# Splitting the last output half-tile into two quarter-width parts, and regrouping the vector program's tail loops

A Trainium2 kernel in raw Bass for eight cores, reviewed for correctness before it was run.

## The reference

~~~python
import numpy as np
import jax
import jax.numpy as jnp
def _softmax(x, axis=-1):
    return jax.nn.softmax(x, axis=axis)
def _gelu(x):
    return jax.nn.gelu(x, approximate=True)
def _silu(x):
    return jax.nn.silu(x)
def _sigmoid(x):
    return jax.nn.sigmoid(x)
def _layernorm(x, axis=-1, eps=1e-5):
    m = jnp.mean(x, axis=axis, keepdims=True)
    v = jnp.var(x, axis=axis, keepdims=True)
    return (x - m) / jnp.sqrt(v + eps)
def _scatter_add(tgt, idx, src, axis=0):
    return tgt.at[idx].add(src)
def _segment_sum(src, seg, n):
    return jax.ops.segment_sum(src, seg, n)
kernel_name = 'mk_seq_preln_d1_jaxref_1024_51de8e'
def setup_inputs(seed: int = 0):
    np.random.seed(seed)
    _w = jnp.asarray
    def _L0_attn_setup():
        import jax, jax.numpy as jnp
        import numpy as np
        B, T, D = (1, 2048, 1024)
        H = 16
        HD = D // H
        WINDOW = 128
        NEG = -10000000000.0
        def _mask(t):
            i = jnp.arange(t)[:, None]
            j = jnp.arange(t)[None, :]
            return ((j <= i) & (j >= i - WINDOW)).astype(jnp.float32)
        def _genetic_fitness(g):
            t = g.shape[2]
            dot = jnp.einsum('bhid,bhjd->bhij', g, g)
            nrm = jnp.linalg.norm(g, axis=-1)
            corr = dot / (nrm[..., :, None] * nrm[..., None, :] + 1e-08)
            corr = jnp.nan_to_num(corr, nan=0.0, posinf=1.0, neginf=-1.0)
            m = _mask(t)[None, None]
            corr = corr * m
            corr = (corr + 1.0) / 2.0
            gene_means = jnp.mean(corr, axis=3)
            denom = gene_means + 0.5
            sum_inv = jnp.sum(1.0 / denom, axis=2, keepdims=True)
            gene_fitness = 1.0 / (denom * sum_inv)
            weighted = corr * gene_fitness[..., None]
            masked = weighted * m + (1.0 - m) * NEG
            return jax.nn.softmax(masked, axis=-1)
        key = jax.random.key(seed)
        ks = jax.random.split(key, 7)
        s = 1.0 / np.sqrt(D)
        return {'x': jax.random.normal(ks[0], (B, T, D), jnp.float32), 'Wg': jax.random.normal(ks[1], (D, D), jnp.float32) * s, 'bg': jax.random.normal(ks[2], (D,), jnp.float32) * 0.01, 'Wv': jax.random.normal(ks[3], (D, D), jnp.float32) * s, 'bv': jax.random.normal(ks[4], (D,), jnp.float32) * 0.01, 'Wo': jax.random.normal(ks[5], (D, D), jnp.float32) * s, 'bo': jax.random.normal(ks[6], (D,), jnp.float32) * 0.01}
    _L0_attn_in = _L0_attn_setup()
    def _L0_ffn_setup():
        import jax, jax.numpy as jnp
        import numpy as np
        import math
        BETA = 0.9
        THRESHOLD = 1.0
        NUM_STEPS = 5
        ALPHA = 2.0
        @jax.custom_vjp
        def spike_fn(u):
            return (u > 0).astype(u.dtype)
        def _spike_fwd(u):
            return (spike_fn(u), u)
        def _spike_bwd(u, g):
            s = jnp.pi / 2.0 * ALPHA * u
            return (g * (ALPHA / 2.0) / (1.0 + s * s),)
        spike_fn.defvjp(_spike_fwd, _spike_bwd)
        key = jax.random.key(seed)
        k1, k2, k3 = jax.random.split(key, 3)
        n_embd = 1024
        x = jax.random.normal(k1, (4, 2048, n_embd), dtype=jnp.float32)
        W_fc = jax.random.normal(k2, (4 * n_embd, n_embd), dtype=jnp.float32) / math.sqrt(n_embd)
        W_proj = jax.random.normal(k3, (n_embd, 4 * n_embd), dtype=jnp.float32) / math.sqrt(4 * n_embd)
        return {'x': x, 'W_fc': W_fc, 'W_proj': W_proj}
    _L0_ffn_in = _L0_ffn_setup()
    _d = {
        "L0_attn_x": _L0_attn_in["x"],
        "L0_attn_Wg": _L0_attn_in["Wg"],
        "L0_attn_bg": _L0_attn_in["bg"],
        "L0_attn_Wv": _L0_attn_in["Wv"],
        "L0_attn_bv": _L0_attn_in["bv"],
        "L0_attn_Wo": _L0_attn_in["Wo"],
        "L0_attn_bo": _L0_attn_in["bo"],
        "L0_ffn_W_fc": _L0_ffn_in["W_fc"],
        "L0_ffn_W_proj": _L0_ffn_in["W_proj"],
    }
    _x0 = _d["L0_attn_x"]
    _d["L0_attn_x"] = jax.random.normal(jax.random.fold_in(jax.random.key(seed), 1), (8, 2048, 1024), dtype=_x0.dtype)
    del _x0
    return _d
def reference(L0_attn_x, L0_attn_Wg, L0_attn_bg, L0_attn_Wv, L0_attn_bv, L0_attn_Wo, L0_attn_bo, L0_ffn_W_fc, L0_ffn_W_proj):
    def _L0_attn_ref(x, Wg, bg, Wv, bv, Wo, bo):
        import jax, jax.numpy as jnp
        import numpy as np
        B, T, D = (1, 2048, 1024)
        H = 16
        HD = D // H
        WINDOW = 128
        NEG = -10000000000.0
        def _mask(t):
            i = jnp.arange(t)[:, None]
            j = jnp.arange(t)[None, :]
            return ((j <= i) & (j >= i - WINDOW)).astype(jnp.float32)
        def _genetic_fitness(g):
            t = g.shape[2]
            dot = jnp.einsum('bhid,bhjd->bhij', g, g)
            nrm = jnp.linalg.norm(g, axis=-1)
            corr = dot / (nrm[..., :, None] * nrm[..., None, :] + 1e-08)
            corr = jnp.nan_to_num(corr, nan=0.0, posinf=1.0, neginf=-1.0)
            m = _mask(t)[None, None]
            corr = corr * m
            corr = (corr + 1.0) / 2.0
            gene_means = jnp.mean(corr, axis=3)
            denom = gene_means + 0.5
            sum_inv = jnp.sum(1.0 / denom, axis=2, keepdims=True)
            gene_fitness = 1.0 / (denom * sum_inv)
            weighted = corr * gene_fitness[..., None]
            masked = weighted * m + (1.0 - m) * NEG
            return jax.nn.softmax(masked, axis=-1)
        b, t, d = x.shape
        g = x @ Wg.T + bg
        v = x @ Wv.T + bv
        g = g.reshape(b, t, H, HD).transpose(0, 2, 1, 3)
        v = v.reshape(b, t, H, HD).transpose(0, 2, 1, 3)
        attn = _genetic_fitness(g)
        out = jnp.einsum('bhij,bhjd->bhid', attn, v)
        out = out.transpose(0, 2, 1, 3).reshape(b, t, d)
        return out @ Wo.T + bo
    def _L0_ffn_ref(x, W_fc, W_proj):
        import jax, jax.numpy as jnp
        import numpy as np
        import math
        BETA = 0.9
        THRESHOLD = 1.0
        NUM_STEPS = 5
        ALPHA = 2.0
        @jax.custom_vjp
        def spike_fn(u):
            return (u > 0).astype(u.dtype)
        def _spike_fwd(u):
            return (spike_fn(u), u)
        def _spike_bwd(u, g):
            s = jnp.pi / 2.0 * ALPHA * u
            return (g * (ALPHA / 2.0) / (1.0 + s * s),)
        spike_fn.defvjp(_spike_fwd, _spike_bwd)
        h = jnp.square(jax.nn.relu(jnp.einsum('bsd,fd->bsf', x, W_fc)))
        y = jnp.einsum('bsf,df->bsd', h, W_proj)
        def step(mem, _):
            reset = jax.lax.stop_gradient(spike_fn(mem - THRESHOLD))
            mem_new = BETA * mem + y - reset * THRESHOLD
            spk = spike_fn(mem_new - THRESHOLD)
            return (mem_new, spk)
        mem0 = jnp.zeros_like(y)
        _, spks = jax.lax.scan(step, mem0, None, length=NUM_STEPS)
        return jnp.sum(spks, axis=0) / NUM_STEPS
    x = L0_attn_x
    x = x + _L0_attn_ref(_layernorm(x, axis=-1), L0_attn_Wg, L0_attn_bg, L0_attn_Wv, L0_attn_bv, L0_attn_Wo, L0_attn_bo)
    x = x + _L0_ffn_ref(_layernorm(x, axis=-1), L0_ffn_W_fc, L0_ffn_W_proj)
    return x
~~~

## The kernel before

This version passed the check below.

Parts that the change does not touch are left out, as marked.

~~~python
import contextlib
import numpy as np
import ml_dtypes
import concourse.bass as bass
import concourse.mybir as mybir
F32 = mybir.dt.float32
BF16 = mybir.dt.bfloat16
AF = mybir.ActivationFunctionType
ALU = mybir.AluOpType
AX = mybir.AxisListType.X
T, D, H, HD, FF = 2048, 1024, 16, 64, 4096
NT = T // 128
NC = D // 128
NF = FF // 128
BLK = 12288
NX = 7
ND = 32
BETA, THRESHOLD, NUM_STEPS = 0.9, 1.0, 5
CONST_VALS = [0.0, 1.0, 1e-8, 1e-5]
def spike_count(y):
    one, beta = np.float32(THRESHOLD), np.float32(BETA)
    mem, n = np.float32(0.0), 0
# ... lines 23 to 39 left out
def build_core():
    nc = bass.Bass("TRN2", target_bir_lowering=False)
    xin = nc.dram_tensor("xin", [T, D], F32, kind="ExternalInput")
    wgT = nc.dram_tensor("wgT", [D, D], F32, kind="ExternalInput")
    wvT = nc.dram_tensor("wvT", [D, D], F32, kind="ExternalInput")
    woT = nc.dram_tensor("woT", [D, D], F32, kind="ExternalInput")
    wfcT = nc.dram_tensor("wfcT", [D, FF], F32, kind="ExternalInput")
    wprojT = nc.dram_tensor("wprojT", [FF, D], F32, kind="ExternalInput")
    bgo = nc.dram_tensor("bgo", [2, D], F32, kind="ExternalInput")
    bvp = nc.dram_tensor("bvp", [128, NC], F32, kind="ExternalInput")
    identb = nc.dram_tensor("identb", [128, 128], BF16, kind="ExternalInput")
    onesf = nc.dram_tensor("onesf", [128, 128], F32, kind="ExternalInput")
    onesb = nc.dram_tensor("onesb", [128, 64], BF16, kind="ExternalInput")
    w64 = nc.dram_tensor("w64", [128, 128], BF16, kind="ExternalInput")
    band = nc.dram_tensor("band", [128, 1024], BF16, kind="ExternalInput")
    constsI = nc.dram_tensor("constsI", [128, 4], F32, kind="ExternalInput")
    out = nc.dram_tensor("out", [T, D], F32, kind="ExternalOutput")
    x2d = nc.dram_tensor("x2d", [T, D], F32)
    xtd = nc.dram_tensor("xtd", [NT, 128, D], BF16)
    es = contextlib.ExitStack()
    def sem(name):
        return es.enter_context(nc.semaphore("sem_" + name))
    KB = 1024
# ... lines 63 to 115 left out
    w += 4 * KB
    xnT = [at(f"xnT{i if i < 2 else i + 2}", w + 2 * KB * i, 1024, BF16) for i in range(5)]
    xnT = xnT[:2] + xnTc + xnT[2:]
    w += 10 * KB
# ... lines 120 to 139 left out
    x2.append(x2c)
    x2r = [at(f"x2r{i}", w + 4 * KB * i, 1024, F32) for i in range(2)]
    w += 8 * KB
    rec = at("rec", w + 2 * KB, 512, F32)
    x2n = at("x2n", w + 4 * KB, 1024, BF16)
    xt2 = [at(f"xt2{i}", w + 6 * KB * i, 1024, BF16) for i in range(2)]
    ob = [at(f"ob{i}", w + 2 * KB * i, 512, F32) for i in range(3)]
    cnt = [at(f"cnt{i}", w + 6 * KB + KB * i, 512, BF16) for i in range(2)]
    w += 8 * KB
    xT2a = at("xT2a", w, 4096, BF16)
    xT2 = [xT2a, xT2b]
    esb = contextlib.ExitStack()
    psT = [esb.enter_context(nc.psum_tensor(f"psT{i}", [128, 1024], BF16)) for i in range(2)]
    esb.close()
    ps = es.enter_context(nc.psum_tensor("ps", [128, 4096], F32))
    def bank(k, n=1):
        return ps[:, 512 * k:512 * (k + n)]
    SB = [6, 2]
    FB = [6, 7, 2, 3]
    YB = [4, 0]
# ... lines 160 to 190 left out
    s_F, s_r, s_h = sem("F"), sem("r"), sem("h")
    s_pj, s_y, s_c, s_o = sem("pj"), sem("y"), sem("c"), sem("o")
    s_x2r = [sem("x2r0"), sem("x2r1")]
    s_out = [sem(f"out{i}") for i in range(3)]
    for i, v in enumerate(CONST_VALS):
        nc.const_aps.register(F32, v, con_sb[:, i:i + 1])
    CST = [(onesb_sb, onesb), (bvp_sb, bvp), (w64_sb, w64)]
    N_CST = 16 * (1 + len(CST))
    TH = spike_thresholds()
# ... lines 200 to 205 left out
    def turned(t, second):
        a = BLK * (t // 4) + (4096 if second else 0)
        return R1[:, a:a + 4096].rearrange("p (c q) -> p c q", c=NC)[
            :, :, 128 * (t % 4):128 * (t % 4) + 128]
# ... lines 210 to 216 left out
    def wfc(k, f):
        src, kk = (wfcA, k) if k < 4 else (wfcB, k - 4)
        return src[:, 4096 * kk + 128 * f:4096 * kk + 128 * f + 128]
    def wproj(f, nh):
        for src, f0, f1 in ((wpA, 0, 8), (wpB, 8, 20), (wpC, 20, 28), (wpD, 28, 32)):
            if f0 <= f < f1:
                return src[:, 1024 * (f - f0) + 512 * nh:1024 * (f - f0) + 512 * nh + 512]
    def hid(f):
        return hA[:, 512 * f:512 * f + 512] if f < 24 else hB[:, 512 * (f - 24):512 * (f - 23)]
    def scores(u):
        ap = bank(SB[u % 2], 2).rearrange("p (a k) -> p a k", a=2)
        return ap[:, :, 128:512] if u < 8 else ap
    def shares(tensor, u):
        ap = tensor[:].rearrange("p (a k) -> p a k", a=2)
        return ap[:, :, 128:512] if u < 8 else ap
    def x_tile(t):
        return xe[t - 2] if 2 <= t < 6 else xa[t % 2]
    def wait_x(engine, t):
        if 2 <= t < 6:
            engine.wait_ge(s_xe[t - 2], 16)
        else:
            engine.wait_ge(s_x[t % 2], 16 * (t // 2 + 1 if t < 2 else t // 2 - 1))
    def gene_bank(t, nh):
        return (1, 4)[nh] if t == 1 else 2 + nh
    def gene_count(t, nh):
        return {(0, 0): 1, (1, 0): 2, (0, 1): 3}.get((t, nh), 2 * t + nh + 1)
    V_ORDER = [(v, 0) for v in range(4)] + [(v, 1) for v in range(4)] + \
        [(v, nh) for v in range(4, NT - 3) for nh in range(2)]
    V_BEHIND = [0, 0, 0, 2, 3, 2, 1, 2, 2, 1, 2, 2, 1, 2, 2, 2]
    V_UNTIL = [sum(V_BEHIND[:t + 1]) for t in range(NT)]
    def values_at(t):
        return range(V_UNTIL[t] - V_BEHIND[t], V_UNTIL[t])
    def v_done(v):
        return V_ORDER.index((v, 1)) + 1
    def value_bank(i):
        return 4 + i % 2
    def wait_turned(engine, t, second):
        if second:
            engine.wait_ge(s_tg2[t % 2], 16 * (t // 2 + 1))
        else:
            engine.wait_ge(s_tg[t % 3], 16 * (t // 3 + 1))
    X2_AT = [tt % 3 for tt in range(12)] + [0, 1, 0, 1]
    def x2_stores(tt):
        return 16 * X2_AT[:tt + 1].count(X2_AT[tt])
    NB = 2 * (NT - 1) + 9 + 1
    def o_chunk(d):
        return d - 5 if 0 <= d - 5 < 2 * NT else None
    def x2_chunk(d):
        return d - 6 if 0 <= d - 6 < 2 * NT else None
    def at_step(d, first):
        return (d - first) // 2 if d >= first and (d - first) % 2 == 0 and \
            (d - first) // 2 < NT else None
    def early_f(d):
        return [2 * (d - ND), 2 * (d - ND) + 1] if d >= ND else []
    N_EARLY = 2 * (NB - ND)
    def sync_program(sp):
        sp.dma_start(out=xa[0][:], in_=xin[0:128, :]).then_inc(s_x[0], 16)
        sp.dma_start(out=con_sb[:], in_=constsI[:]).then_inc(s_con, 16)
        sp.dma_start(out=ident_sb[:], in_=identb[:]).then_inc(s_id, 16)
        sp.dma_start(out=bgB[0:1, :], in_=bgo[0:1, :]).then_inc(s_bg, 16)
        sp.dma_start(out=onesf_sb[:], in_=onesf[:]).then_inc(s_bg, 16)
        sp.dma_start(out=xa[1][:], in_=xin[128:256, :]).then_inc(s_x[1], 16)
        sp.wait_ge(s_wg[0], 16)
        sp.dma_start(out=xe[0][:], in_=xin[256:384, :]).then_inc(s_xe[0], 16)
        sp.dma_start(out=band_sb[:, 0:256], in_=band[:, 0:256]).then_inc(s_bd, 16)
        sp.wait_ge(s_wg[1], 16)
        sp.dma_start(out=xe[1][:], in_=xin[384:512, :]).then_inc(s_xe[1], 16)
        def load_x(t):
            sp.wait_ge(s_xn, t - 1)
            sp.dma_start(out=x_tile(t)[:], in_=xin[128 * t:128 * (t + 1), :]
                         ).then_inc(s_xe[t - 2] if t < 6 else s_x[t % 2], 16)
        load_x(4)
        for t in range(2, NT + 2):
            if t < 5:
                load_x(t + 3)
            elif 5 < t < NT - 2:
                load_x(t + 2)
            if t == 6:
                sp.dma_start(out=band_sb[:, 256:1024], in_=band[:, 256:1024]).then_inc(s_cst, 16)
                for dst, src in CST:
                    sp.dma_start(out=dst[:], in_=src[:]).then_inc(s_cst, 16)
            if t == 8:
                sp.dma_start(out=bo_sb[:], in_=bass.AP(bgo, D, [[0, 128], [1, D]])
                             ).then_inc(s_bo, 16)
            if 2 <= t <= NT + 1:
                q = t - 2
                sp.wait_ge(s_gh, q + 1)
                sp.dma_start_transpose(out=turned(q, False), in_=ghat[q % 3][:]
                                       ).then_inc(s_tg[q % 3], 16)
# ... lines 306 to 318 left out
        def load_xT2(b):
            for i in range(2):
                sp.wait_ge(s_xst[i], 16 * 2 * b)
            if b >= 2:
                sp.wait_ge(s_F, NF * (b - 1))
            sp.dma_start(out=xT2[b % 2][:].rearrange("p (t k) -> p t k", t=4),
                         in_=xtd[4 * b:4 * b + 4, :, :].rearrange("t p k -> p t k")
                         ).then_inc(s_xT2[b], 16)
        def load_x2r(tt):
            if tt >= 2:
                sp.wait_ge(s_o, 2 * tt - 2)
            sp.wait_ge(s_x2st[X2_AT[tt]], x2_stores(tt))
            sp.dma_start(out=x2r[tt % 2][:], in_=x2d[128 * tt:128 * (tt + 1), :]
                         ).then_inc(s_x2r[tt % 2], 16)
        def store_xt(tt):
            sp.wait_ge(s_xt2, tt + 1)
            sp.dma_start(out=xtd[tt, :, :], in_=xt2[tt % 2][:]).then_inc(s_xst[tt % 2], 16)
        sp.wait_ge(s_V, 2 * NT - 4)
        sp.wait_ge(s_inv, NT)
        for t in range(NT - 3, NT):
            wait_turned(sp, t, False)
        for t in range(NT - 2, NT):
            wait_turned(sp, t, True)
        load_xr(0)
        load_xr(1)
        for tt in range(NT):
            sp.wait_ge(s_x2, 2 * tt + 2)
            if tt + 2 < NT:
                load_xr(tt + 2)
            sp.dma_start(out=x2d[128 * tt:128 * (tt + 1), :], in_=x2[X2_AT[tt]][:]
                         ).then_inc(s_x2st[X2_AT[tt]], 16)
            if tt - 1 >= 4:
                store_xt(tt - 1)
        store_xt(NT - 1)
        load_xT2(1)
        sp.wait_ge(s_x2n, NT)
        for tt in range(11, NT):
            sp.wait_ge(s_x2st[X2_AT[tt]], x2_stores(tt))
        load_x2r(0)
        load_x2r(1)
        for tt in range(NT):
            if tt % 4 == 0 and tt // 4 + 2 < 4:
                load_xT2(tt // 4 + 2)
            for nh in range(2):
                n = 2 * tt + nh
                sp.wait_ge(s_o, n + 1)
                sp.dma_start(out=out[128 * tt:128 * (tt + 1), 512 * nh:512 * nh + 512],
                             in_=ob[n % 3][:]).then_inc(s_out[n % 3], 16)
            if tt + 2 < NT:
                load_x2r(tt + 2)
        for i in range(3):
            sp.wait_ge(s_out[i], 16 * len(range(i, 2 * NT, 3)))
    def gpsimd_program(gp):
        def load_cols(dst, src, nh, s):
            gp.dma_start(out=dst[:].rearrange("p (c d) -> p c d", c=NC)[:, :, 512 * nh:512 * nh + 512],
                         in_=src[:].rearrange("(c p) d -> p c d", p=128)[:, :, 512 * nh:512 * nh + 512]
                         ).then_inc(s, 16)
        for nh in range(2):
            load_cols(wg_sb, wgT, nh, s_wg[nh])
        gp.wait_ge(s_wg[1], 16)
        load_cols(wv_sb, wvT, 0, s_wv[0])
        gp.wait_ge(s_bd, 16)
        wait_x(gp, 3)
        wait_x(gp, 4)
        load_cols(wv_sb, wvT, 1, s_wv[1])
        def load_wfc(k):
            dst = wfcA[:, 4096 * k:4096 * (k + 1)] if k < 4 else wfcB[:, 4096 * (k - 4):4096 * (k - 3)]
            gp.dma_start(out=dst, in_=wfcT[128 * k:128 * (k + 1), :]).then_inc(s_wfc, 16)
        for t in range(NT):
            if t == NT - 1:
                gp.wait_ge(s_G, 2 * NT)
                load_wfc(0)
                load_wfc(1)
            if 5 <= t < 13:
                c = t - 5
                gp.dma_start(out=wo_sb[:, 1024 * c:1024 * c + 1024],
                             in_=woT[128 * c:128 * c + 128, :]).then_inc(s_wo, 16)
            gp.wait_ge(s_inv, t + 1)
            gp.wait_ge(s_gh, min(t + 2, NT))
            if t >= 2:
                wait_turned(gp, t - 2, True)
            gp.tensor_tensor(heads(gh2[t % 2][:]), heads(ghat[t % 3][:]),
                             by_head(inv_sb, H * t, 256), ALU.mult).then_inc(s_g2, 1)
        gp.wait_ge(s_PV, 4)
        gp.wait_ge(s_Vh, 4)
# ... lines 404 to 424 left out
    def tensor_program(te):
        def turn(dst, src):
            for c in range(NC):
                mm = te.transpose(dst[:, 128 * c:128 * c + 128], src[:, 128 * c:128 * c + 128],
                                  ident_sb[:])
            return mm
        def turn_x(t):
            te.wait_ge(s_xn, t + 1)
# ... lines 433 to 435 left out
        def value_half(v, nh, at_bank):
            for k in range(NC):
                mm = te.matmul(bank(at_bank), xnT[v % NX][:, 128 * k:128 * k + 128],
                               wv_sb[:, 1024 * k + 512 * nh:1024 * k + 512 * nh + 512],
                               start=(k == 0), stop=(k == NC - 1))
            return mm
        def values(i):
            v, nh = V_ORDER[i]
# ... lines 444 to 450 left out
        def last_values(v, nh):
# ... lines 452 to 455 left out
            elif v == NT - 1:
                te.wait_ge(s_vh, nh + 1)
            value_half(v, nh, nh).then_inc(s_Vh if v >= NT - 2 else s_V, 1)
        def genes(t, nh):
            if nh == 0:
# ... lines 461 to 469 left out
            for k in range(NC):
                mm = te.matmul(bank(gene_bank(t, nh)), xnT[t % NX][:, 128 * k:128 * k + 128],
                               wg_sb[:, 1024 * k + 512 * nh:1024 * k + 512 * nh + 512],
                               start=(k == 0), stop=(k == NC - 1))
            mm.then_inc(s_G, 1)
        def window(q):
            te.wait_ge(s_gh, q + 1)
            if q == 0:
                te.wait_ge(s_bs, 1)
            for nh in range(2):
                if q > 0:
                    te.wait_ge(s_pw, 2 * q - 1 + nh)
                    te.matmul(bank(6 + nh), bandm[:, 0:128],
                              ghat[(q - 1) % 3][:, 512 * nh:512 * nh + 512],
                              start=True, stop=False)
                te.matmul(bank(6 + nh), bandm[:, 128:256],
                          ghat[q % 3][:, 512 * nh:512 * nh + 512],
                          start=(q == 0), stop=True).then_inc(s_W, 1)
# ... lines 488 to 490 left out
        for nh in range(2):
            mm = te.matmul(bank(4 + nh), onesf_sb[0:1, :], bgB[0:1, 512 * nh:512 * nh + 512],
                           start=True, stop=True)
        mm.then_inc(s_bm, 1)
        def constant_row(nh):
            if nh == 0:
# ... lines 497 to 499 left out
            for c in range(NC):
                mm = te.matmul(bank(nh), bvrep[:, 128 * c:128 * c + 128],
                               wo_sb[:, 1024 * c + 512 * nh:1024 * c + 512 * nh + 512],
                               start=(c == 0), stop=(c == NC - 1))
            mm.then_inc(s_cm, 1)
        genes(0, 0)
        turn_x(1)
# ... lines 507 to 551 left out
        def score(u):
# ... lines 553 to 566 left out
            if qa > 0:
                for a in range(2):
                    te.matmul(bank(b0 + a)[:, 0:128], gT(qa - 1, p, 64 * a), g2T(qa, p, 64 * a),
                              start=True, stop=True)
            for a in range(2):
                te.matmul(bank(b0 + a)[:, 128:384], gT(qa, p, 64 * a), g2T(qa, p, 64 * a, 2),
                          start=True, stop=True)
            for a in range(2):
                mm = te.matmul(bank(b0 + a)[:, 384:512], gT(qa + 1, p, 64 * a),
                               g2T(qa + 1, p, 64 * a), start=True, stop=True)
            mm.then_inc(s_S, 1)
        def weigh(d, what, dst, s):
            for k in range(2):
# ... lines 580 to 596 left out
                for a in range(2):
                    mm = te.matmul(dst[64 * a:64 * a + 64, c0 + 128:c0 + 256], lhs(qa + 1, a),
                                   e[:, 512 * a + 384:512 * a + 512], start=False, stop=True,
                                   tile_position=(0, 64 * a))
            mm.then_inc(s, 1)
        def first_matrix(F):
            b, f = F // NF, F % NF
            if F == 0:
                te.wait_ge(s_wfc, 16 * NC)
            if f == 0:
                if b == 0:
                    te.wait_ge(s_xt2, 4)
                else:
                    te.wait_ge(s_xT2[b], 16)
            if F >= 4:
                te.wait_ge(s_r, F - 3)
            elif F == 0:
                te.wait_ge(s_e, 2 * ND)
            for k in range(NC):
                if b == 0:
                    rhs = xT2a[:, 512 * k:512 * k + 512]
                else:
                    rhs = xT2[b % 2][:].rearrange("p (t k q) -> p t k q", t=4, k=NC)[:, :, k, :]
                mm = te.matmul(bank(FB[F % 4]), wfc(k, f), rhs, start=(k == 0),
                               stop=(k == NC - 1))
            mm.then_inc(s_F, 1)
        def second_matrix(b):
            for tti in range(4):
                tt = 4 * b + tti
                y0 = YB[tt % 2]
                if tt == 0:
                    te.wait_ge(s_pv, ND)
                    te.wait_ge(s_ln, ND)
                if tt == 1:
                    te.wait_ge(s_x2, 2 * NT)
                    te.wait_ge(s_xt2, NT)
                if tt >= 2:
                    te.wait_ge(s_y, 2 * tt - 2)
                order = [(f, nh) for f in range(NF) for nh in range(2)]
                if tt == NT - 1:
                    order = [(f, nh) for nh in range(2) for f in range(NF)]
                for f, nh in order:
                    if tti == 0 and nh == 0:
                        te.wait_ge(s_h, NF * b + f + 1)
                    if tt == 0 and nh == 0 and f in (0, 8, 20, 28):
                        te.wait_ge(s_wp[(0, 8, 20, 28).index(f)], 16)
                    mm = te.matmul(bank(y0 + nh), hid(f)[:, 128 * tti:128 * tti + 128],
                                   wproj(f, nh), start=(f == 0), stop=(f == NF - 1))
                    if f == NF - 1:
                        mm.then_inc(s_pj, 1)
        score(0)
        score(1)
        last_values(NT - 3, 1)
        for d in range(NB):
            oc = o_chunk(d)
            if oc is not None:
                tt, nh = oc // 2, oc % 2
                g = tt // 2
                te.wait_ge(s_pv, 4 * (g + 1))
                if tt > 0:
                    te.wait_ge(s_x2, 2 * tt - 1 + nh)
                else:
                    te.wait_ge(s_ch, 2)
                    te.wait_ge(s_vh, 3 + nh)
                if nh == 1 and tt >= 2:
                    te.wait_ge(s_xt2, tt - 1)
                te.matmul(bank(nh), w64_sb[:], cvh[:, 512 * nh:512 * nh + 512], start=True,
                          stop=False)
                for c in range(NC):
                    mm = te.matmul(bank(nh),
                                   pvT[g % 2][:, 256 * c + 128 * (tt % 2):256 * c + 128 * (tt % 2) + 128],
                                   wo_sb[:, 1024 * c + 512 * nh:1024 * c + 512 * nh + 512],
                                   start=False, stop=(c == NC - 1))
                mm.then_inc(s_O, 1)
            if d < ND and 2 * d + 2 < 2 * ND:
                score(2 * d + 2)
            tt = at_step(d, 9)
            if tt is not None:
                te.wait_ge(s_x2n, tt + 1)
                te.wait_ge(s_x2, min(2 * NT, 2 * tt + 4))
                turn(psT[1], x2n).then_inc(s_t2, 1)
            if d < ND:
# ... lines 679 to 683 left out
                if d > 0:
                    te.wait_ge(s_ln, d)
                else:
                    te.wait_ge(s_vev, 2 * NT - 6)
                if d == 1:
                    te.wait_ge(s_vev, 2 * NT - 4)
                weigh(d, "ones", bank(5), s_den)
                if d > 0:
                    te.wait_ge(s_pv, d)
                weigh(d, "v", bank(4), s_PV)
            for f in early_f(d):
                first_matrix(f)
        for b in range(4):
            for f in range(NF):
                if b > 0 or f >= N_EARLY:
                    first_matrix(NF * b + f)
            second_matrix(b)
    def vector_program(ve):
# ... lines 702 to 711 left out
        def shift(t):
            m = mv[:, 2 * (t % 4):2 * (t % 4) + 1]
            ve.wait_ge(s_rs, t + 1)
            ve.scalar_tensor_tensor(m, m, -1.0, rstd[:, t % 4:t % 4 + 1], ALU.mult, ALU.mult
                                    ).then_inc(s_nm, 1)
        stats(0)
# ... lines 718 to 720 left out
        def added(t, nh):
            ve.wait_ge(s_G, gene_count(t, nh))
            if t >= 2:
                ve.wait_ge(s_sq, t - 1)
                ve.wait_ge(s_gh, t - 1)
            ve.tensor_tensor(g_sb[t % 2][:, 512 * nh:512 * nh + 512], bank(gene_bank(t, nh)),
                             bgB[:, 512 * nh:512 * nh + 512], ALU.add).then_inc(s_g, 1)
        def lengths(t):
            ve.wait_ge(s_sq, t + 1)
            ve.tensor_reduce(ssq[:, 16 * (t % 2):16 * (t % 2) + 16], heads(gsq[:]), AX, ALU.add
                             ).then_inc(s_ssq, 1)
        def unit_genes(t):
# ... lines 733 to 737 left out
            ve.tensor_tensor(heads(ghat[t % 3][:]), heads(g_sb[t % 2][:]),
                             by_head(rq, 16 * (t % 2), 32), ALU.mult).then_inc(s_gh, 1)
        def products(q):
            for nh in range(2):
                ve.wait_ge(s_W, 2 * q + nh + 1)
                ve.wait_ge(s_ge, q)
                ve.tensor_tensor(prod[:, 512 * nh:512 * nh + 512], bank(6 + nh),
                                 ghat[q % 3][:, 512 * nh:512 * nh + 512], ALU.mult
                                 ).then_inc(s_pw, 1)
        def summed(q):
            ve.wait_ge(s_pw, 2 * q + 2)
            if q >= 2:
                ve.wait_ge(s_inv, q - 1)
            ve.tensor_reduce(gene[:, 16 * (q % 2):16 * (q % 2) + 16], heads(prod[:]), AX, ALU.add
                             ).then_inc(s_ge, 1)
        ve.wait_ge(s_bb, 1)
# ... lines 754 to 762 left out
        ve.wait_ge(s_bd, 16)
        ve.tensor_scalar(bandm[:], band_sb[:, 0:256], 1.0 / (2 * T), None, ALU.mult
                         ).then_inc(s_bs, 1)
        unit_genes(0)
# ... lines 767 to 811 left out
        for nh in range(2):
            ve.wait_ge(s_cm, nh + 1)
            if nh == 0:
                ve.wait_ge(s_V, v_done(NT - 5))
            ve.tensor_tensor(cvec[:, 512 * nh:512 * nh + 512], bank(nh),
                             bo_sb[:, 512 * nh:512 * nh + 512], ALU.add).then_inc(s_cv, 1)
        ve.wait_ge(s_is, 1)
        ve.tensor_reduce(isum[:], ps[:, 512 * 6:512 * 6 + 256].rearrange("p (t h) -> p h t", h=H),
                         AX, ALU.add).then_inc(s_sm, 1)
        ve.wait_ge(s_sm, 1)
        ve.reciprocal(irec[:], isum[:]).then_inc(s_sm, 1)
        ve.wait_ge(s_sm, 2)
        for a in range(2):
            ve.tensor_scalar(scale2[64 * a:64 * a + 64, :],
                             irec[64 * a:64 * a + 64, :].rearrange("p (c a) -> p a c", a=2)[:, a, :],
                             0.5, None, ALU.mult).then_inc(s_sm, 1)
        ve.wait_ge(s_sm, 4)
        def scaled(u):
            g, p = u // 8, u % 8
            if g % 2 == 0 and u < 2 * ND:
# ... lines 832 to 834 left out
                a = BLK * (g // 2) + 512 * p
                ve.tensor_scalar(R1[:, a:a + 512], R1[:, a:a + 512], scale2[:, p:p + 1], None,
                                 ALU.mult).then_inc(s_scl, 1)
        for u in range(4):
            scaled(u)
        def masked(u):
            ve.wait_ge(s_e, u + 1)
            e = shares(e_sb[u % 4], u)
            ve.tensor_tensor(e, e, shares(band_sb, u), ALU.mult).then_inc(s_m, 1)
        def squared(F):
            b, f = F // NF, F % NF
            ve.wait_ge(s_r, F + 1)
            if f == 0 and b > 0:
                ve.wait_ge(s_pj, 8 * b)
            ve.tensor_tensor(hid(f), frb[F % 3][:], frb[F % 3][:], ALU.mult).then_inc(s_h, 1)
        for d in range(NB):
            if d < ND:
                masked(2 * d)
# ... lines 853 to 855 left out
            oc = x2_chunk(d)
            if oc is not None:
                tt, nh = oc // 2, oc % 2
                ve.wait_ge(s_O, oc + 1)
                ve.wait_ge(s_xr[tt % 2], 16 * (tt // 2 + 1))
                if tt >= 3:
                    ve.wait_ge(s_x2st[X2_AT[tt]], x2_stores(tt) - 16)
                ve.tensor_tensor(x2[X2_AT[tt]][:, 512 * nh:512 * nh + 512], bank(nh),
                                 xr[tt % 2][:, 512 * nh:512 * nh + 512], ALU.add).then_inc(s_x2, 1)
            for f in early_f(d - 1):
                squared(f)
            if 0 < d <= ND:
                q = d - 1
# ... lines 869 to 875 left out
                if g >= 2 and q % 4 == 0:
                    ve.wait_ge(s_O, 4 * (g - 1))
                ve.tensor_tensor(pvT[g % 2][:, 512 * (q % 4):512 * (q % 4) + 512], bank(4), rec[:],
                                 ALU.mult).then_inc(s_pv, 1)
            if 1 <= d <= 4:
                n = d - 1
                ve.wait_ge(s_Vh, n + 1)
                ve.wait_ge(s_cv, 2)
                ve.tensor_copy(vtile(NT - 2 + n // 2)[:, 512 * (n % 2):512 * (n % 2) + 512],
                               bank(n % 2)).then_inc(s_vh, 1)
            if d == 2:
                ve.tensor_copy(cvh[:], cvec[:]).then_inc(s_ch, 1)
            if d == 3:
                ve.wait_ge(s_ch, 1)
                ve.tensor_tensor(cvh[64:128, :], cvec[64:128, :], cvh[64:128, :], ALU.subtract
                                 ).then_inc(s_ch, 1)
            tt = at_step(d, 7)
            if tt is not None:
                ve.wait_ge(s_x2, 2 * tt + 2)
                if tt >= 2:
                    ve.wait_ge(s_mv2, tt - 1)
                else:
                    ve.wait_ge(s_mv, NT)
                for i in range(2):
                    ve.bn_stats(st6[tt % 2][:, 6 * i:6 * i + 6], x2[X2_AT[tt]][:, 512 * i:512 * i + 512]
                                ).then_inc(s_bn2, 1)
                ve.wait_ge(s_bn2, 2 * tt + 2)
                ve.bn_aggr(mv[:, 2 * (tt % 4):2 * (tt % 4) + 2], st6[tt % 2][:]).then_inc(s_mv2, 1)
            tt = at_step(d, 8)
            if tt is not None:
                ve.wait_ge(s_rs2, tt + 1)
                if tt > 0:
                    ve.wait_ge(s_t2, tt)
                ve.tensor_scalar(x2n[:], x2[X2_AT[tt]][:], mv[:, 2 * (tt % 4):2 * (tt % 4) + 1],
                                 rstd[:, tt % 4:tt % 4 + 1], ALU.subtract, ALU.mult
                                 ).then_inc(s_x2n, 1)
        def spikes(tt, nh):
            n = 2 * tt + nh
            y = bank(YB[tt % 2] + nh)
            ve.wait_ge(s_pj, n + 1)
            ve.tensor_scalar(cnt[n % 2][:], y, TH[0], None, ALU.is_gt).then_inc(s_c, 1)
            for k in range(1, NUM_STEPS):
                ve.wait_ge(s_c, 4 * n + k)
                if k == 1 and n > 0:
                    ve.wait_ge(s_o, n)
                op = ve.scalar_tensor_tensor(cnt[(n + k) % 2][:], y, TH[k], cnt[(n + k - 1) % 2][:],
                                             ALU.is_gt, ALU.add)
                op.then_inc(s_c if k < NUM_STEPS - 1 else s_y, 1)
            ve.wait_ge(s_y, n + 1)
            ve.wait_ge(s_x2r[tt % 2], 16 * (tt // 2 + 1))
            if n >= 3:
                ve.wait_ge(s_out[n % 3], 16 * (n // 3))
            ve.scalar_tensor_tensor(ob[n % 3][:], cnt[(n + NUM_STEPS - 1) % 2][:], 1.0 / NUM_STEPS,
                                    x2r[tt % 2][:, 512 * nh:512 * nh + 512], ALU.mult, ALU.add
                                    ).then_inc(s_o, 1)
        for f in early_f(NB - 1):
            squared(f)
        for b in range(4):
            for f in range(NF):
                if b > 0 or f >= N_EARLY:
                    squared(NF * b + f)
            if b == 0:
                for i in range(2):
                    ve.wait_ge(s_xst[i], 16 * 6)
                ve.wait_ge(s_t2, NT)
            for tti in range(4):
                for nh in range(2):
                    spikes(4 * b + tti, nh)
    def scalar_program(sc):
        sc.wait_ge(s_con, 16)
        def rstd_of(t, s_in, s_mid, s_done):
            sc.wait_ge(s_in, t + 1)
            sc.activation(lnv[:, t % 4:t % 4 + 1], mv[:, 2 * (t % 4) + 1:2 * (t % 4) + 2], AF.Ln,
                          bias=1e-5).then_inc(s_mid, 1)
            sc.wait_ge(s_mid, t + 1)
            sc.activation(rstd[:, t % 4:t % 4 + 1], lnv[:, t % 4:t % 4 + 1], AF.Exp, scale=-0.5
                          ).then_inc(s_done, 1)
        def out_x(t):
            sc.wait_ge(s_trx, t + 1)
            if t >= NX:
                sc.wait_ge(s_V, v_done(t - NX))
            sc.activation(xnT[t % NX][:], psT[0][:], AF.Identity).then_inc(s_xT, 1)
        def out_v(i):
            v, nh = V_ORDER[i]
            sc.wait_ge(s_V, i + 1)
            sc.activation(vtile(v)[:, 512 * nh:512 * nh + 512], bank(value_bank(i)),
                          AF.Identity).then_inc(s_vev, 1)
        def normed(t):
            sc.wait_ge(s_nm, t + 1)
            if t >= 2:
                sc.wait_ge(s_trx, t - 1)
            sc.activation(xn[t % 2][:], x_tile(t)[:], AF.Identity,
                          bias=mv[:, 2 * (t % 4):2 * (t % 4) + 1], scale=rstd[:, t % 4:t % 4 + 1]
                          ).then_inc(s_xn, 1)
        rstd_of(0, s_mv, s_lv, s_rs)
        normed(0)
        out_x(0)
        sc.wait_ge(s_bm, 1)
        sc.activation(bgB[:], bank(4, 2), AF.Identity).then_inc(s_bb, 1)
        rstd_of(1, s_mv, s_lv, s_rs)
        normed(1)
# ... lines 977 to 991 left out
        def squares(t):
            sc.wait_ge(s_g, 4 if t == 1 else 2 * t + 2 if t else 3)
            if t > 0:
                sc.wait_ge(s_ssq, t)
# ... lines 996 to 1045 left out
        def last_v(nh):
            sc.wait_ge(s_V, 2 * (NT - 3) + nh + 1)
            sc.activation(vtile(NT - 3)[:, 512 * nh:512 * nh + 512], bank(nh), AF.Identity
                          ).then_inc(s_vev, 1)
        def exps(u):
# ... lines 1051 to 1056 left out
        def relu(F):
# ... lines 1058 to 1060 left out
            if F >= 3:
                sc.wait_ge(s_h, F - 2)
            sc.activation(frb[F % 3][:], bank(FB[F % 4]), AF.Relu).then_inc(s_r, 1)
        def out_t(tt):
            sc.wait_ge(s_t2, tt + 1)
            if tt < 4:
                dst = xT2a[:].rearrange("p (c q) -> p c q", c=NC)[:, :, 128 * tt:128 * tt + 128]
                sc.activation(dst, psT[1][:].rearrange("p (c q) -> p c q", c=NC), AF.Identity
                              ).then_inc(s_xt2, 1)
            else:
                if tt >= 6:
                    sc.wait_ge(s_xst[tt % 2], 16 * ((tt - 4) // 2))
                sc.activation(xt2[tt % 2][:], psT[1][:], AF.Identity).then_inc(s_xt2, 1)
        for d in range(NB):
            if d < ND:
                exps(2 * d)
                if at_step(d, 10) is not None:
                    out_t(at_step(d, 10))
                exps(2 * d + 1)
# ... lines 1080 to 1082 left out
            if 0 < d <= ND:
                q = d - 1
                sc.wait_ge(s_den, q + 1)
                if q > 0:
                    sc.wait_ge(s_pv, q)
                else:
                    sc.wait_ge(s_inv, NT)
                    for t in range(NT - 3, NT):
                        wait_turned(sc, t, False)
                    sc.wait_ge(s_g2, NT)
                sc.activation(rec[:], bank(5), AF.Ln).then_inc(s_ln, 1)
                sc.wait_ge(s_ln, q + 1)
                sc.activation(rec[:], rec[:], AF.Exp, scale=-1.0).then_inc(s_rec, 1)
            tt = at_step(d, 8)
            if tt is not None:
                rstd_of(tt, s_mv2, s_lv2, s_rs2)
            if d >= ND - 1 and at_step(d, 9) is not None:
                out_t(at_step(d, 9))
            for f in early_f(d):
                relu(f)
        for F in range(N_EARLY, 4 * NF):
# ... lines 1104 to 1111 left out
def prep_inputs(xb, Wg, bg, Wv, bv, Wo, bo, W_fc, W_proj):
# ... lines 1113 to 1117 left out
    return {
# ... lines 1119 to 1130 left out
        "band": np.tile(band, (1, 4)).astype(bf),
        "constsI": np.tile(np.array([CONST_VALS], dtype=f32), (128, 1)),
# ... lines 1133 to 1151 left out
~~~

## The change

The end of the kernel is serial: the last projection matmuls, then the spike count, then the store. The change cuts the last 512-column half into two 256-column parts, numbered by a shared `part(n)`, so that the spike count and store of the first part overlap the matmuls of the second. The tensor, vector and sync programs all walk the same `N_PART` = 33 parts, and the vector tail becomes a single loop over `n`.

~~~diff
--- before.py
+++ after.py
@@ -268,8 +268,13 @@
             (d - first) // 2 < NT else None
     def early_f(d):
         return [2 * (d - ND), 2 * (d - ND) + 1] if d >= ND else []
     N_EARLY = 2 * (NB - ND)
+    N_PART = 2 * NT + 1
+    def part(n):
+        if n < 2 * NT - 1:
+            return n // 2, n % 2, 0, 512
+        return NT - 1, 1, 256 * (n - 2 * NT + 1), 256 * (n - 2 * NT + 2)
     def sync_program(sp):
         sp.dma_start(out=xa[0][:], in_=xin[0:128, :]).then_inc(s_x[0], 16)
         sp.dma_start(out=con_sb[:], in_=constsI[:]).then_inc(s_con, 16)
         sp.dma_start(out=ident_sb[:], in_=identb[:]).then_inc(s_id, 16)
@@ -358,17 +363,17 @@
         load_x2r(1)
         for tt in range(NT):
             if tt % 4 == 0 and tt // 4 + 2 < 4:
                 load_xT2(tt // 4 + 2)
-            for nh in range(2):
-                n = 2 * tt + nh
+            for n in range(2 * tt, 2 * tt + 2 if tt < NT - 1 else N_PART):
+                nh, q0, q1 = part(n)[1:]
                 sp.wait_ge(s_o, n + 1)
-                sp.dma_start(out=out[128 * tt:128 * (tt + 1), 512 * nh:512 * nh + 512],
-                             in_=ob[n % 3][:]).then_inc(s_out[n % 3], 16)
+                sp.dma_start(out=out[128 * tt:128 * (tt + 1), 512 * nh + q0:512 * nh + q1],
+                             in_=ob[n % 3][:, q0:q1]).then_inc(s_out[n % 3], 16)
             if tt + 2 < NT:
                 load_x2r(tt + 2)
         for i in range(3):
-            sp.wait_ge(s_out[i], 16 * len(range(i, 2 * NT, 3)))
+            sp.wait_ge(s_out[i], 16 * len(range(i, N_PART, 3)))
     def gpsimd_program(gp):
         def load_cols(dst, src, nh, s):
             gp.dma_start(out=dst[:].rearrange("p (c d) -> p c d", c=NC)[:, :, 512 * nh:512 * nh + 512],
                          in_=src[:].rearrange("(c p) d -> p c d", p=128)[:, :, 512 * nh:512 * nh + 512]
@@ -631,12 +636,19 @@
                     te.wait_ge(s_x2, 2 * NT)
                     te.wait_ge(s_xt2, NT)
                 if tt >= 2:
                     te.wait_ge(s_y, 2 * tt - 2)
-                order = [(f, nh) for f in range(NF) for nh in range(2)]
                 if tt == NT - 1:
-                    order = [(f, nh) for nh in range(2) for f in range(NF)]
-                for f, nh in order:
+                    for n in range(2 * NT - 2, N_PART):
+                        nh, q0, q1 = part(n)[1:]
+                        for f in range(NF):
+                            mm = te.matmul(bank(y0 + nh)[:, q0:q1],
+                                           hid(f)[:, 128 * tti:128 * tti + 128],
+                                           wproj(f, nh)[:, q0:q1], start=(f == 0),
+                                           stop=(f == NF - 1))
+                        mm.then_inc(s_pj, 1)
+                    continue
+                for f, nh in [(f, nh) for f in range(NF) for nh in range(2)]:
                     if tti == 0 and nh == 0:
                         te.wait_ge(s_h, NF * b + f + 1)
                     if tt == 0 and nh == 0 and f in (0, 8, 20, 28):
                         te.wait_ge(s_wp[(0, 8, 20, 28).index(f)], 16)
@@ -908,40 +920,38 @@
                     ve.wait_ge(s_t2, tt)
                 ve.tensor_scalar(x2n[:], x2[X2_AT[tt]][:], mv[:, 2 * (tt % 4):2 * (tt % 4) + 1],
                                  rstd[:, tt % 4:tt % 4 + 1], ALU.subtract, ALU.mult
                                  ).then_inc(s_x2n, 1)
-        def spikes(tt, nh):
-            n = 2 * tt + nh
-            y = bank(YB[tt % 2] + nh)
+        def spikes(n):
+            tt, nh, q0, q1 = part(n)
+            y = bank(YB[tt % 2] + nh)[:, q0:q1]
             ve.wait_ge(s_pj, n + 1)
-            ve.tensor_scalar(cnt[n % 2][:], y, TH[0], None, ALU.is_gt).then_inc(s_c, 1)
+            ve.tensor_scalar(cnt[n % 2][:, q0:q1], y, TH[0], None, ALU.is_gt).then_inc(s_c, 1)
             for k in range(1, NUM_STEPS):
                 ve.wait_ge(s_c, 4 * n + k)
                 if k == 1 and n > 0:
                     ve.wait_ge(s_o, n)
-                op = ve.scalar_tensor_tensor(cnt[(n + k) % 2][:], y, TH[k], cnt[(n + k - 1) % 2][:],
-                                             ALU.is_gt, ALU.add)
+                op = ve.scalar_tensor_tensor(cnt[(n + k) % 2][:, q0:q1], y, TH[k],
+                                             cnt[(n + k - 1) % 2][:, q0:q1], ALU.is_gt, ALU.add)
                 op.then_inc(s_c if k < NUM_STEPS - 1 else s_y, 1)
             ve.wait_ge(s_y, n + 1)
             ve.wait_ge(s_x2r[tt % 2], 16 * (tt // 2 + 1))
             if n >= 3:
                 ve.wait_ge(s_out[n % 3], 16 * (n // 3))
-            ve.scalar_tensor_tensor(ob[n % 3][:], cnt[(n + NUM_STEPS - 1) % 2][:], 1.0 / NUM_STEPS,
-                                    x2r[tt % 2][:, 512 * nh:512 * nh + 512], ALU.mult, ALU.add
+            ve.scalar_tensor_tensor(ob[n % 3][:, q0:q1], cnt[(n + NUM_STEPS - 1) % 2][:, q0:q1],
+                                    1.0 / NUM_STEPS,
+                                    x2r[tt % 2][:, 512 * nh + q0:512 * nh + q1], ALU.mult, ALU.add
                                     ).then_inc(s_o, 1)
-        for f in early_f(NB - 1):
-            squared(f)
         for b in range(4):
             for f in range(NF):
                 if b > 0 or f >= N_EARLY:
                     squared(NF * b + f)
             if b == 0:
                 for i in range(2):
                     ve.wait_ge(s_xst[i], 16 * 6)
                 ve.wait_ge(s_t2, NT)
-            for tti in range(4):
-                for nh in range(2):
-                    spikes(4 * b + tti, nh)
+            for n in range(8 * b, 8 * b + 8 if b < 3 else N_PART):
+                spikes(n)
     def scalar_program(sc):
         sc.wait_ge(s_con, 16)
         def rstd_of(t, s_in, s_mid, s_done):
             sc.wait_ge(s_in, t + 1)
~~~

## The check

The check is the build for the chip, then a run in the instruction-level simulator with its race detector on. The run must end, and the outputs must be finite and agree with the reference within bounds. The ways it can end:

A. it passes
B. a data race: two accesses to the same memory (SBUF, PSUM or DRAM) that nothing orders, a PSUM bank conflict among them
C. a semaphore race: a wait that different increments can meet, or an increment or clear that is not ordered with a wait and can change what the wait sees
D. deadlock or hang: instructions wait on each other for ever, whether the build finds the cycle, the simulator stops, or the run times out
E. NaN or inf turns up in an output or on the way
F. wrong values: finite, but they differ from the reference by more than the check allows
G. a read of memory that was never written or still holds another tile's data, or an access out of bounds
H. the build refuses the kernel: no space, an operand or instruction that the hardware rules do not allow, or a check of the builder such as low-precision accumulation
I. the chip stops the program with an error

## The review, before the run

**Constants.** `NB = 2 * (NT - 1) + 9 + 1` is 40 and `ND` is 32. So `N_EARLY` = 16, and `early_f(d)` gives F = 0..15 for d = 32..39.

**Squares of the first block (s_h), the least trusted place.**
- The tensor and scalar programs call `early_f(d)` inside `for d in range(NB)`, so F = 0..15 are multiplied and rectified there.
- The vector loop runs one step behind, with `for f in early_f(d - 1): squared(f)`. Its last trip has d - 1 = 38, which gives F = 12 and 13.
- F = 14 and 15 came only from `for f in early_f(NB - 1): squared(f)` after the loop. The diff deletes those two lines.
- The block loop that follows still skips them: `if b > 0 or f >= N_EARLY` starts at 16. Nothing visible writes `hid(14)` or `hid(15)` for block 0 any more, and `s_h` loses two increments.

**Does anything stop before the second matrix?**
- After the loop `s_h` is 14. `relu(16)` needs `s_h` ≥ 14 and runs.
- `squared(16)` then needs `s_r` ≥ 17, which is met, and makes `s_h` 15.
- `relu(17)` needs 15 and runs, and this continues in lockstep. At each F ≥ 17 the scalar wait `F - 2` equals exactly what the squares through F - 1 supply.
- `squared(31)` leaves `s_h` at 30. `frb[F % 3]` is not overwritten under a reader on the way.

**`second_matrix(0)`, tt = 0.**
- The tensor engine waits with `te.wait_ge(s_h, NF * b + f + 1)`. f = 14 and 15 pass on the counts of squares 16 and 17, so it reads stale `hid(14)` and `hid(15)`.
- f = 29 needs 30 and passes. f = 30 needs 31 while `s_h` is 30.
- The only incrementer is the vector engine. It has left the block 0 squares and sits in `spikes(0)` at `ve.wait_ge(s_pj, n + 1)`, which needs 1.
- `s_pj` first rises at f = 31 of this same tensor loop. That closes a cycle.
- Scalar waits in `relu(32)` for a first-matrix product that the tensor engine issues only after `second_matrix(0)`. Sync waits on `s_o` ≥ 1. No engine can move.

**Could the stale read be reported first?** `hA` is 12288 bf16 wide, the same size as one `BLK` of R1. An overlay on finite bf16 data that the tensor engine already consumed is plausible, but its placement is not shown. If those bytes were unwritten or flagged as stale, G or E would come before the hang.

**The split itself.**
- `part(31)` is columns 0–256 and `part(32)` is 256–512 of tt = 15, nh = 1. Slices agree in the matmul, `cnt`, `ob`, `x2r` and the store.
- `s_pj` gets 33 increments, against waits up to 33.
- `s_c` gains 4 per part, matching `4 * n + k`. `s_y` and `s_o` gain 1 per part.
- `ob[32 % 3]` is `ob[2]`, used ten times before; the wait is 16·(32 // 3) = 160, which is right.
- The final `s_out` waits are 16·11 for each of the three. Parts 0..32 give 11 stores each.
- `cnt` reuse is still ordered by `s_y` and `s_o`. The `s_x2r` waits do not change.
- The missing `s_h` waits in the tt = 15 branch are harmless, because tti is 3 there.

**A second doubtful place.** Parts 31 and 32 both live in bank 1 (`YB[1] + 1`) on all four quadrants. The tensor engine goes from part 31 to part 32 with no wait, while `spikes(31)` reads columns 0–256 of that bank. The Trainium skill's PSUM page says that a TensorE write and a VectorE read of one bank and quadrant at once is a collision, even at disjoint columns. The `start` of part 32 clears only written-bits, so part 31's sums survive. This lies in block 3, well after the block 0 stall, so it would matter only once the stall is repaired.

**Safe.** Build rules: the 256-column slices stay within one bank and dtypes do not change. Numerics of the spike thresholds are untouched.

Chances: A 1%, B 5%, C 1%, D 87%, E 1%, F 1%, G 3%, H 1%, I 0%.

Forecast: D.

## The result

The version read memory that it had not written, or went out of bounds.

~~~text
RuntimeError: Attempt to read data for sbuf tensor hA_89 (id: 52) accessed memory that's potentially conflicting with
  - R1_80 (line 65, 
~~~

## The repair

A later version passed the same check. Against the failing version:

~~~diff
--- before.py
+++ after.py
@@ -268,18 +268,20 @@
             (d - first) // 2 < NT else None
     def early_f(d):
         return [2 * (d - ND), 2 * (d - ND) + 1] if d >= ND else []
     N_EARLY = 2 * (NB - ND)
     N_PART = 2 * NT + 1
     def part(n):
         if n < 2 * NT - 1:
             return n // 2, n % 2, 0, 512
         return NT - 1, 1, 256 * (n - 2 * NT + 1), 256 * (n - 2 * NT + 2)
+    def part_bank(n):
+        return YB[part(n)[0] % 2] + part(n)[1] if n < N_PART - 1 else FB[2]
     def sync_program(sp):
         sp.dma_start(out=xa[0][:], in_=xin[0:128, :]).then_inc(s_x[0], 16)
         sp.dma_start(out=con_sb[:], in_=constsI[:]).then_inc(s_con, 16)
         sp.dma_start(out=ident_sb[:], in_=identb[:]).then_inc(s_id, 16)
         sp.dma_start(out=bgB[0:1, :], in_=bgo[0:1, :]).then_inc(s_bg, 16)
         sp.dma_start(out=onesf_sb[:], in_=onesf[:]).then_inc(s_bg, 16)
         sp.dma_start(out=xa[1][:], in_=xin[128:256, :]).then_inc(s_x[1], 16)
         sp.wait_ge(s_wg[0], 16)
         sp.dma_start(out=xe[0][:], in_=xin[256:384, :]).then_inc(s_xe[0], 16)
@@ -631,23 +633,25 @@
                 y0 = YB[tt % 2]
                 if tt == 0:
                     te.wait_ge(s_pv, ND)
                     te.wait_ge(s_ln, ND)
                 if tt == 1:
                     te.wait_ge(s_x2, 2 * NT)
                     te.wait_ge(s_xt2, NT)
                 if tt >= 2:
                     te.wait_ge(s_y, 2 * tt - 2)
-                if tt == NT - 1:
-                    for n in range(2 * NT - 2, N_PART):
+                if tt >= NT - 2:
+                    for n in range(2 * tt, 2 * tt + 2 if tt == NT - 2 else N_PART):
                         nh, q0, q1 = part(n)[1:]
+                        if n == N_PART - 1:
+                            te.wait_ge(s_r, 4 * NF)
                         for f in range(NF):
-                            mm = te.matmul(bank(y0 + nh)[:, q0:q1],
+                            mm = te.matmul(bank(part_bank(n))[:, q0:q1],
                                            hid(f)[:, 128 * tti:128 * tti + 128],
                                            wproj(f, nh)[:, q0:q1], start=(f == 0),
                                            stop=(f == NF - 1))
                         mm.then_inc(s_pj, 1)
                     continue
                 for f, nh in [(f, nh) for f in range(NF) for nh in range(2)]:
                     if tti == 0 and nh == 0:
                         te.wait_ge(s_h, NF * b + f + 1)
                     if tt == 0 and nh == 0 and f in (0, 8, 20, 28):
@@ -917,36 +921,38 @@
             if tt is not None:
                 ve.wait_ge(s_rs2, tt + 1)
                 if tt > 0:
                     ve.wait_ge(s_t2, tt)
                 ve.tensor_scalar(x2n[:], x2[X2_AT[tt]][:], mv[:, 2 * (tt % 4):2 * (tt % 4) + 1],
                                  rstd[:, tt % 4:tt % 4 + 1], ALU.subtract, ALU.mult
                                  ).then_inc(s_x2n, 1)
         def spikes(n):
             tt, nh, q0, q1 = part(n)
-            y = bank(YB[tt % 2] + nh)[:, q0:q1]
+            y = bank(part_bank(n))[:, q0:q1]
             ve.wait_ge(s_pj, n + 1)
             ve.tensor_scalar(cnt[n % 2][:, q0:q1], y, TH[0], None, ALU.is_gt).then_inc(s_c, 1)
             for k in range(1, NUM_STEPS):
                 ve.wait_ge(s_c, 4 * n + k)
                 if k == 1 and n > 0:
                     ve.wait_ge(s_o, n)
                 op = ve.scalar_tensor_tensor(cnt[(n + k) % 2][:, q0:q1], y, TH[k],
                                              cnt[(n + k - 1) % 2][:, q0:q1], ALU.is_gt, ALU.add)
                 op.then_inc(s_c if k < NUM_STEPS - 1 else s_y, 1)
             ve.wait_ge(s_y, n + 1)
             ve.wait_ge(s_x2r[tt % 2], 16 * (tt // 2 + 1))
             if n >= 3:
                 ve.wait_ge(s_out[n % 3], 16 * (n // 3))
             ve.scalar_tensor_tensor(ob[n % 3][:, q0:q1], cnt[(n + NUM_STEPS - 1) % 2][:, q0:q1],
                                     1.0 / NUM_STEPS,
                                     x2r[tt % 2][:, 512 * nh + q0:512 * nh + q1], ALU.mult, ALU.add
                                     ).then_inc(s_o, 1)
+        for f in early_f(NB - 1):
+            squared(f)
         for b in range(4):
             for f in range(NF):
                 if b > 0 or f >= N_EARLY:
                     squared(NF * b + f)
             if b == 0:
                 for i in range(2):
                     ve.wait_ge(s_xst[i], 16 * 6)
                 ve.wait_ge(s_t2, NT)
             for n in range(8 * b, 8 * b + 8 if b < 3 else N_PART):
~~~

## Which parts matter

Each of these was run through the same check:

- only the part of the repair at lines 277 to 277 (from `def sync_program(sp):`) of the failing version: read memory that it had not written, or went out of bounds, as before
- only the part of the repair at lines 944 to 944 (from `for b in range(4):`) of the failing version: failed with a data race ("PsumBankConflict: PSUM bank conflict (core 0): DVE READ(ps) and the earlier PE WRITE(ps) both use PSUM bank 1, partitions 0-31, and nothing orders them: the earlier instruction is PE instruction #4321 and engine DVE is only synchronized with PE instructions through #4289. Two engines may not access one 2048-byte PSUM bank within the same 32-partition quadrant at the same time, reads included and whether or not their bytes overlap (here partitions 0-127 on PE and 0-127 on DVE): the bank is one single-ported RAM per partition and the hardware does not arbi")
- the repair without its part at lines 640 to 644 (from `if tt == NT - 1:`) of the failing version: failed with a data race ("PsumBankConflict: PSUM bank conflict (core 0): DVE READ(ps) and the earlier PE WRITE(ps) both use PSUM bank 1, partitions 0-31, and nothing orders them: the earlier instruction is PE instruction #4321 and engine DVE is only synchronized with PE instructions through #4289. Two engines may not access one 2048-byte PSUM bank within the same 32-partition quadrant at the same time, reads included and whether or not their bytes overlap (here partitions 0-127 on PE and 0-127 on DVE): the bank is one single-ported RAM per partition and the hardware does not arbi")
- the repair without its part at lines 926 to 926 (from `y = bank(YB[tt % 2] + nh)[:, q0:q1]`) of the failing version: gave wrong values ("output 0 (8, 2048, 1024): relative error 6.384e-02 (under 2e-2 is asked for); farthest at (1, 1944, 835): 2.4069161415100098 for 1.405383586883545")
- the repair without its part at lines 944 to 944 (from `for b in range(4):`) of the failing version: read memory that it had not written, or went out of bounds, as before

## Why

**The fault.** The change deletes two lines that stood after the vector program's step loop: `for f in early_f(NB - 1):` and `squared(f)`. `NB` is 40 and `ND` is 32, so `early_f(d)` covers F = 0..15 over d = 32..39. The vector loop lags by one step: `for f in early_f(d - 1):` ends at d - 1 = 38, that is F = 12 and 13. The block loop skips everything below `N_EARLY` = 16 through `if b > 0 or f >= N_EARLY:`. The deleted lines were the only visible writers of `hid(14)` and `hid(15)` in block 0.

**How the message comes about.** `s_h` is 14 after the step loop. `squared(16)` raises it to 15 and `squared(17)` to 16. In `second_matrix(0)` with tt = 0, the tensor engine runs `te.wait_ge(s_h, NF * b + f + 1)`. For f = 14 it asks for 15, which `squared(16)` supplies. The count is met by another chunk's increment, and the matmul reads `hid(14)`, columns 7168 onward of `hA`.

Block 0 is the first use of `hA` for these chunks, so they held no earlier hidden values. The tool says that the read of `hA_89` touched memory potentially conflicting with `R1_80`: those bytes still belonged to the older tensor, and the read was refused.

**What would come next (not run).** In tensor order the wait at f = 30 comes after these reads and before f = 31, where `s_pj` first rises. It asks for 31, and all block 0 squares leave `s_h` at 30. In vector order block 0's squares are finished, `spikes(0)` waits for `s_pj` of 1, and block 1's squares come after it. Each would wait for the other.

**The repair.**
- Putting back the two lines at 944 cures this fault: each chunk has its writer and `s_h` again counts one per chunk. The repair without this part fails as before, and the helper at 277 alone also fails as before.
- Line 944 alone exposes a second fault, a `PsumBankConflict` on bank 1. In the failing version parts 31 and 32 both lie in bank `YB[1] + 1` = 1, and no wait stands between them. The vector engine reads part 31 while the tensor engine writes part 32. The gap from #4289 to #4321 is 32, equal to `NF`. That fits the ends of those two parts, if each matmul counts as one instruction.
- Lines 277, 640 to 644 and 926 move part 32 to `FB[2]`, bank 2. Without 640 to 644 the conflict stays.
- Without 926 the matmul goes to bank 2 and the vector engine still reads bank 1. The worst element is at row 1944 = 15·128 + 24 and column 835 = 512 + 323, which is inside part 32.

These three parts have nothing to do with the reported read.

**Not settled.** The message is cut off and names neither the instruction nor f. The placement of `hA` over `R1` is in lines left out. No run isolates `te.wait_ge(s_r, 4 * NF)` or the extension to `tt >= NT - 2`. The former looks already implied, because the tensor engine waited for `s_h` of 128 at tt = 12 and `squared(127)` waits for `s_r` of 128.

## On a chip

Yes, by the code: a chip would not refuse the read, so the matmuls for f = 14 and 15 would use leftover bytes, and the kernel would then hang at f = 30; neither was run on a chip. Once the first fault is repaired, the second could also do harm: the Trainium skill's PSUM page says that a TensorE write and a VectorE read in one bank and quadrant at the same time raise a collision error, and that colliding readers mostly get wrong data.

## The review in hindsight

The review named the cause, the deleted squares of F = 14 and 15, and said that the tensor engine "reads stale `hid(14)` and `hid(15)`". It nevertheless chose D and gave G 3%.

The step that went wrong is: "An overlay on finite bf16 data that the tensor engine already consumed is plausible, but its placement is not shown." It took it as likely that finite leftover data would be read without complaint, although the review's next sentence allowed that G or E would come first if the bytes were "unwritten or flagged as stale". The simulator refuses a matmul's read of bytes that still belong to an earlier tile, however finite they are.

The placement did not need to be known to doubt D. Block 0 is the first visible use of `hA`, so `hid(14)` was either never written or still another tensor's, and the simulator refuses a read of either. In the review's own trace the read stands at f = 14 and the hang at f = 30 of the same tensor loop, so a refused read is reported first.

The warning about parts 31 and 32 sharing bank 1 was right: the run with only line 944 repaired failed there.

## What to carry to other kernels

When loops around a software-pipelined step loop are regrouped, list the indices each remaining loop covers for every engine, and check that the lagging engine's last trip still has an owner. A wait on a running count proves that enough increments arrived, not that this chunk was written: with one producer missing, later chunks' increments satisfy the earlier waits. When one missing write leads to both a stale read and a hang, place the two in the consumer's program order to see which is reported first. When a PSUM result is split to overlap reading with writing, give the parts different banks, check that every earlier user of the new bank is ordered before the write, and move the writer and the reader together.
